# A change to a kernel

A Trainium2 kernel in raw Bass. Each change is traced through the code before it is run; then its result is given, and at the end why.

## The inputs

From the reference program:

~~~python
kernel_name = 'mk_decoder_preln_d1_seqx_r8_b0f0e4'
~~~

The reference program's inputs, by name, type and shape:

~~~text
x: float32 [64, 64, 128]
ctx_1024: float32 [64, 64, 128]
L0_attn_Wv: float32 [128, 128]
L0_attn_bv: float32 [128]
L0_attn_Wo: float32 [128, 128]
L0_attn_bo: float32 [128]
L0_ffn_router_w: float32 [7, 128]
L0_ffn_routing_bias: float32 [7]
L0_ffn_sw1: float32 [352, 128]
L0_ffn_sw2: float32 [128, 352]
L0_ffn_sw3: float32 [352, 128]
L0_ffn_ew1: float32 [7, 352, 128]
L0_ffn_ew2: float32 [7, 128, 352]
L0_ffn_ew3: float32 [7, 352, 128]
~~~

## The kernel

This version passes the check below. Parts that the changes do not touch are left out, as marked.

~~~python
from contextlib import ExitStack
import concourse.bass as bass
from concourse import mybir
P = 128
D = 128
S = 64
B = 64
H = 16
DK = D // H
NB = P // S
U = B // NB
G = 2
HG = H // G
HP = H // 2
E = 7
NE = E + 1
I = 352
NTOK = B * S
CH = 3
LAST = I - (CH - 1) * P
SLOTS = (NTOK + E * (P - 1)) // P
NROW = 4
HALF = D + 2
ROW = 2 * HALF
WT, TOK = D, D + 1
LATE = 20
END = 4
EARLY = 4
SPLIT = 8
# ... lines 30 to 35 stand in the diff
NOWHERE = 1.0e6
EPS = 1e-5
KNEE = 8.0
# ... lines 39 to 44 left out
def build(nc, x, ctxk, ctxv, wv, bv, wo, bo, rw, rb, wup, wdn, ident, hmask, tri, small, tokens, out):
    ctx = ExitStack()
    with ctx:
        def sb(name, shape, dt=F32):
            return ctx.enter_context(nc.sbuf_tensor(name, shape, dt))
        sems = {}
        def sem(name):
            if name not in sems:
                sems[name] = ctx.enter_context(nc.semaphore(name))
            return sems[name]
# ... lines 55 to 58 left out
        rows_all = sb("rows_all", [P, U, ROW])
        h_all = rows_all[:, :, 0:D]
        meta = rows_all[:, :, WT:HALF]
        x_all = rows_all[:, :, HALF:HALF + D]
        spare = ring[:, SLOTS * ROW:]
        rest = spare[:, 0:380]
        early_up = [spare[:, 380 + CH * P * i:380 + CH * P * (i + 1)] for i in range(2)]
        early_y = [spare[:, 380 + 2 * CH * P + D * i:380 + 2 * CH * P + D * (i + 1)] for i in range(EARLY)]
        hT_all = sb("hT_all", [P, U, D])
        wup_sb = sb("wup_sb", [P, NE, 2 * I])
# ... lines 69 to 71 left out
        rw_sb = sb("rw_sb", [P, VW])
# ... lines 73 to 81 left out
        rb_sb = sb("rb_sb", [P, E])
        id_sb = sb("id_sb", [P, P])
# ... lines 84 to 91 left out
        mhalf = sb("mhalf", [P, 2])
# ... lines 93 to 95 left out
        mv = [sb(f"mv{i}", [P, 3, 2]) for i in range(2)]
# ... lines 97 to 100 left out
        xn = {k: sb(f"xn_{k}", [P, D]) for k in "ps"}
# ... lines 102 to 105 left out
        v_s = [sb(f"v_s{i}", [P, 2 * 2 * P]) for i in range(2)]
# ... lines 107 to 115 left out
        half_spread = lambda b, n: spread[S * b:S * (b + 1), 4 * n:4 * (n + 1), S * b:S * (b + 1)].rearrange(
            "p d (h q) -> p d h q", h=H)
# ... lines 118 to 125 stand in the diff
        ps_o = {"s": bank[4], "x": bank[5]}
        ps_wT = {k: ps_o[k][:, 0:G * P].rearrange("p (g q) -> p g q", g=G) for k in "sx"}
# ... lines 128 to 139 stand in the diff
        token = [sb(f"token{i}", [P, 1], I32) for i in range(NROW)]
        routed_rows = sb("routed_rows", [P, END, D])
# ... lines 142 to 144 left out
        wtile = [sb(f"wtile{i}", [P, 2 * I]) for i in range(2)]
        gT = [sb(f"gT{i}", [P, CH, P]) for i in range(2)]
        ps_gate = [bank[0], bank[1]]
        ps_up = [bank[2], bank[3]]
        ps_y = [bank[6][:, 0:D], bank[7][:, 0:D]]
        ps_fhT = [bank[4][:, 0:P], bank[5][:, 0:P]]
        rt = {n: sb(f"rt_{n}", [P, U, E]) for n in ("l", "cl", "q", "pr", "t", "ml", "key", "eq", "oh")}
        r1 = {n: sb(f"r1_{n}", [P, U]) for n in ("max", "win", "q", "p", "tw", "rtw", "c1", "pos")}
# ... lines 153 to 159 left out
        def down_weights(eng, c, experts, name):
            rows = slice(0 if c < CH - 1 else P - LAST, P)
# ... lines 162 to 164 left out
        def at(unit):
            return unit + 1
        def steps(eng, body, n, head, tail, turn=2):
            for t in range(head):
                body(t, t % turn)
            with eng.Fori(0, (n - head - tail) // turn) as i:
                for k in range(turn):
                    body(i * turn + (head + k), (head + k) % turn)
            for t in range(n - tail, n):
                body(t, t % turn)
# ... lines 175 to 184 stand in the diff
                body(t, u, lambda k: 0 <= u[k] < U)
        def wait_apart(eng, *waits):
# ... lines 187 to 202 left out
        hs_dram = nc.dram_tensor("sorted_rows", (SLOTS * P, ROW), F32, kind="Internal").ap()
        hs_halves = hs_dram.rearrange("r (k c) -> (r k) c", k=2)
# ... lines 205 to 208 left out
        def _(sp):
# ... lines 210 to 220 left out
            def cross_keys(c, heads):
                units = slice(CHUNK * c, CHUNK * (c + 1))
                place = slice(CHUNK * (c % 2), CHUNK * (c % 2 + 1))
                for g in range(G):
                    for h in heads:
                        rows = slice(S * g + DK * h, S * g + DK * (h + 1))
# ... lines 227 to 234 left out
            def cross_values(u):
                if u >= RING:
                    sp.wait_ge(sem("x_pv"), G * (u - RING + 1))
                for h2 in range(2):
                    rows = slice(S * h2, S * (h2 + 1))
# ... lines 240 to 251 left out
                    sp.wait_ge(sem("s_on"), at(u["out"]))
# ... lines 253 to 281 left out
            def prefill_of_step(t):
                first, last = [min(max(s - 6, 0), U - 6) + min(max(s - 14, 0), SLOTS - U + 6) for s in (t, t + 1)]
# ... lines 284 to 295 left out
            sp.wait_ge(sem("h_sent"), 16 * (U - LATE))
# ... lines 297 to 325 left out
        def _(pool):
# ... lines 327 to 334 left out
            nc.gpsimd.memset(rw_sb[:, E:VW], 0.0).then_inc(sem("pad_zero"), 1)
# ... lines 336 to 355 left out
                    pool.wait_ge(sem("s_mv"), at(u["q"]))
                    if u["q"] >= 1:
                        pool.wait_ge(sem("s_qT"), u["q"])
                    nc.gpsimd.tensor_scalar(xn["s"][:], x_all[:, u["q"], :], mv[i][:, 0, 0:1], None,
                                            ALU.subtract).then_inc(sem("s_xn"), 1)
# ... lines 361 to 364 left out
                        pool.wait_ge(sem("x_mv"), at(u["st_x"]))
# ... lines 366 to 369 left out
                        pool.wait_ge(sem("x_xn"), u["st_x"] - 1)
# ... lines 371 to 377 left out
                    pool.wait_ge(sem("s_mv"), at(u["q"]))
# ... lines 379 to 401 left out
                    pool.wait_ge(sem("x_on"), at(u["on_x"]))
# ... lines 403 to 415 left out
            def root_s(t, u):
                i = t % 2
                pool.wait_ge(sem("s_mv"), at(u))
                pool.wait_ge(sem("s_rs"), u)
                nc.gpsimd.tensor_scalar(ve[:, 0:1], mv[i][:, 0, 1:2], EPS, float(DK), ALU.add, ALU.mult).then_inc(sem("s_ve"), 1)
                pool.wait_ge(sem("x_exp"), G * (u - 1))
                pool.wait_ge(sem("s_ve"), at(u))
                nc.gpsimd.tensor_tensor(rs[i][:, 0:1], ve[:, 0:1], mhalf[:, 0:1], ALU.pow).then_inc(sem("s_rs"), 1)
            def add_x(u):
                pool.wait_ge(sem("x_on"), at(u))
                nc.gpsimd.tensor_tensor(x_all[:, u, :], x_all[:, u, :],
                                        on["x"][:].rearrange("p a c d -> p (a c d)"), ALU.add).then_inc(sem("x_x"), 1)
            def finish_x(t, u):
                i = t % 2
                pool.wait_ge(sem("x_mv"), at(u))
                nc.gpsimd.tensor_scalar(ve[:, 1:3], mv[i][:, 1:3, 1], EPS, None, ALU.add).then_inc(sem("px_ve"), 1)
                pool.wait_ge(sem("p_xn"), U)
                pool.wait_ge(sem("x_xn"), u - 1)
                nc.gpsimd.tensor_scalar(nmean[i][:, 1:3], mv[i][:, 1:3, 0], -1.0, None, ALU.mult).then_inc(sem("px_mean"), 1)
                pool.wait_ge(sem("px_ve"), px_turn(t))
                nc.gpsimd.tensor_tensor(rs[i][:, 1:3], ve[:, 1:3], mhalf[:], ALU.pow).then_inc(sem("px_rs"), 1)
                pool.wait_ge(sem("px_rs"), px_turn(t))
                pool.wait_ge(sem("px_mean"), px_turn(t))
                normed("x", t, u, h_all[:, u, :], None)
            pool.wait_ge(sem("p_xn"), U)
# ... lines 441 to 456 stand in the diff
            root_s(35, U - 1)
            finish_x(35, U - 4)
# ... lines 459 to 496 stand in the diff
                pause(pieces)
                pieces += 1
# ... lines 499 to 503 left out
            def put(s, p):
                wait_apart(pool, ("f_y", at(s + FIRST)))
                put_rows(p)
            for s in range(PATCHED):
                pool.wait_ge(sem("f_y"), at(s + FIRST))
                pool.wait_ge(sem(f"c_x{s}"), 16)
                nc.gpsimd.tensor_tensor(yrow[s][:], yrow[s][:], hs_all[:, s, HALF:HALF + D], ALU.add).then_inc(sem("patched"), 1)
# ... lines 511 to 520 left out
        def _(pe):
# ... lines 522 to 528 left out
            def scores(k, u, q, keys):
                if u >= 1:
                    pe.wait_ge(sem(f"{k}_prT"), G * u)
                for g, b in ((0, 0), (1, 1), (0, 1), (1, 0)):
                    last = nc.tensor.matmul(ps_s[k][g][S * b:S * (b + 1), :], q[S * g:S * (g + 1), S * b:S * (b + 1)],
                                            keys[S * g:S * (g + 1), b, :, :].rearrange("p h k -> p (h k)"),
                                            start=True, stop=True)
                last.then_inc(sem(f"{k}_sc"), 1)
            def turn(k, u, g):
                pe.wait_ge(sem(f"{k}_exp"), G * u + g + 1)
                for i in range(4):
                    last = nc.tensor.transpose(ps_s[k][g][:, i * P:(i + 1) * P],
                                               pr[k][:, g, 2 * i:2 * i + 2, :].rearrange("p h k -> p (h k)"), id_sb[:])
                last.then_inc(sem(f"{k}_turn"), 1)
            def weigh(k, u, g, values):
# ... lines 544 to 546 left out
                for b in range(NB):
                    for i in range(4):
                        pair = NB * (4 * g + i) + b
                        last = nc.tensor.matmul(ps_wT[k][VW * i:VW * (i + 1), g, S * b:S * (b + 1)],
                                                values[:, VW * pair:VW * (pair + 1)],
                                                prT[k][:, g, i, S * b:S * (b + 1)], start=True, stop=True,
                                                tile_position=(0, VW * i))
                last.then_inc(sem(f"{k}_pv"), 1)
            def turn_back(k, u):
                pe.wait_ge(sem(f"{k}_oe"), at(u))
                for g in range(G):
                    last = nc.tensor.transpose(ps_w[k][:, P * g:P * (g + 1)], oT[k][:, g, :], id_sb[:])
                last.then_inc(sem(f"{k}_ot"), 1)
            def turn_rows(n):
                pe.wait_ge(sem("x_xn"), HT_BATCHES[n][-1] + 1)
# ... lines 562 to 586 stand in the diff
            def cross_scores(u):
                if u % CHUNK == 0:
# ... lines 589 to 595 left out
            def turn_output(u):
# ... lines 597 to 601 left out
                nc.tensor.transpose(ps_oT, orow[u % 2][:], id_sb[:]).then_inc(sem("s_oT"), 1)
            def project(u):
                pe.wait_ge(sem("s_onT"), at(u))
                nc.tensor.matmul(ps_wo, onT[:], wo_sb[:], start=True, stop=True).then_inc(sem("s_wo"), 1)
            def body(t, u, live):
# ... lines 607 to 610 left out
                if live("proj"):
                    pe.wait_ge(sem("p_xnT"), at(u["proj"]))
                    for b in range(NB):
                        for j in range(4):
                            h2, k = j // 2, S * b + VW * (j % 2)
                            last = nc.tensor.matmul(
# ... lines 617 to 620 left out
                    for j in range(4):
                        rows = slice(VW * j, VW * (j + 1))
                        last = nc.tensor.matmul(ps_pT[rows, :], wv_sb[:, rows], xnT[:], start=True, stop=True, tile_position=(0, VW * j))
# ... lines 624 to 626 left out
                    pe.wait_ge(sem("prepared"), 2)
# ... lines 628 to 669 left out
            def project_last(n):
                pe.wait_ge(sem("pad_zero"), 3)
                pe.wait_ge(sem(f"z_spread{n}"), 2)
                for d in range(4 * n, 4 * (n + 1)):
                    last = nc.tensor.matmul(ps_last, spread[:, d, :], wo_turn[:, d, :], start=(d == 0), stop=(d == DK - 1))
                if n == 1:
                    last.then_inc(sem("s_wo"), 1)
            def scores_last():
                pe.wait_ge(sem("r_hTall"), 1)
                pe.wait_ge(sem("x_q"), U)
                scores("s", U, qT, kx[:, (U - 1) % RING, :, :, :])
            def weigh_last(g):
# ... lines 682 to 687 stand in the diff
            query(U - 2)
            turn_rows(1)
# ... lines 690 to 692 left out
            turn_rows(2)
            cross_weighed(U - 3)
            pe.wait_ge(sem("r_hTall"), 2)
# ... lines 696 to 702 stand in the diff
            pe.wait_ge(sem("x_prT"), G * (U - 1) - 1)
            turn_rows(4)
            cross_weighed(U - 2)
            turn("s", U, 1)
            turn_back("x", U - 2)
            turn_rows(5)
# ... lines 709 to 735 stand in the diff
                else:
                    pe.wait_ge(sem("f_g"), at(n) - EARLY)
                if isinstance(n, int) and 2 <= n < EARLY + 2:
                    pe.wait_ge(sem("y_out"), at(n) - 2)
                elif not early_unit(n):
                    pe.wait_ge(sem("f_y"), at(n) - 2)
# ... lines 742 to 756 stand in the diff
            pe.wait_ge(sem("l_router"), N_ROUTER)
            pe.wait_ge(sem("chosen"), 1)
            by_et = rt["oh"][:].rearrange("p u e -> p e u")
            nc.tensor.matmul(ps_pre, tri_sb[:, 0, :], by_et, start=True, stop=True)
            nc.tensor.matmul(ps_tot, tri_sb[:, 1, :], by_et, start=True, stop=True).then_inc(sem("counted"), 1)
            for n in range(EARLY):
                down(n, n % 2, E)
                if n + 3 < EARLY + 2:
                    early_bank(n + 3)
# ... lines 766 to 775 stand in the diff
                if not early_unit(s):
                    pe.wait_ge(sem("f_hT"), at(s) - 2)
                nc.tensor.transpose(ps_fhT[p], fx[p][:], id_sb[:]).then_inc(sem("c_hT"), 1)
            def routed_up(s, p):
                pe.wait_ge(sem("c_w"), at(s))
                pe.wait_ge(sem("f_hT"), at(s))
                up(s + FIRST, p, wtile[p][:], fhT[p][:])
            def routed(s, p):
                tail = isinstance(s, int)
                down(s + FIRST, p, expert_of(s, mybir.EngineType.PE))
# ... lines 786 to 794 left out
            pe.wait_ge(sem("l_w"), 16 * (E + CH))
# ... lines 796 to 808 left out
        def _(act):
# ... lines 810 to 815 left out
            def exp(k, t, u, g):
# ... lines 817 to 819 left out
                nc.scalar.activation(pr[k][:, g, :, :], pr[k][:, g, :, :], ACT.Exp,
                                     scale=rs[t % 2][:, 0:1] if k == "x" else float(DK) ** -0.5).then_inc(sem(f"{k}_exp"), 1)
# ... lines 822 to 826 left out
            def evicted(k, u):
                act.wait_ge(sem(f"{k}_pv"), G * at(u))
                if u >= 1:
                    act.wait_ge(sem(f"{k}_ot"), u)
                nc.scalar.copy(oT[k][:], ps_wT[k]).then_inc(sem(f"{k}_oe"), 1)
            def bulk_of_step(t):
# ... lines 833 to 835 left out
                if t in x_steps:
                    first = RING + 4 + 2 * x_steps.index(t)
# ... lines 838 to 847 left out
            def turned_rows(n):
                act.wait_ge(sem("r_hT"), n + 1)
                units = HT_BATCHES[n]
                nc.scalar.copy(hT_all[:, units[0]:units[-1] + 1, :].rearrange("p u d -> p (u d)"),
                               hT_bank[n][:, 0:P * len(units)]).then_inc(sem("r_hTall"), 1)
            def query(u):
                act.wait_ge(sem("s_qT"), at(u))
# ... lines 855 to 862 left out
            def body(t, u, live):
# ... lines 864 to 878 left out
                if live("proj"):
                    if u["proj"] >= 2:
                        act.wait_ge(sem("s_pv"), G * (u["proj"] - 1))
                    for h2 in range(2):
                        rows = slice(S * h2, S * (h2 + 1))
                        last = nc.scalar.copy(v_s[u["proj"] % 2][rows, :].rearrange("p (a b e) -> p b a e", a=HP, b=NB)[:, :, :, DK * h2:DK * (h2 + 1)],
# ... lines 885 to 898 left out
                if live("xT"):
# ... lines 900 to 903 left out
                    nc.scalar.copy(xnT[:], ps_xT).then_inc(sem("p_xnT"), 1)
                if t == 1:
                    act.wait_ge(sem("vx_zero"), 1)
                    for h2 in range(2):
                        ones = sums_of(vx[:, :, :].rearrange("p u c -> p (u c)"), h2)
                        nc.scalar.activation(ones, zero[S * h2:S * (h2 + 1), 0:1].unsqueeze(2).broadcast_to(list(ones.shape)),
                                             ACT.Exp).then_inc(sem("vx_ready"), 1)
                if t == 2:
                    nc.scalar.copy(kx_second, zero[:, 0:1].broadcast_to([P, CHUNK * NB * HG * S])).then_inc(sem("kx_zero1"), 1)
                if live("q"):
                    exp("x", t, u["q"], 1)
            phase_a(body, last=LAST_FULL)
            def exp_last(g):
# ... lines 917 to 925 stand in the diff
            query(U - 2)
            turned_rows(1)
            query(U - 1)
            turned_rows(2)
            evicted("x", U - 3)
            turned_rows(3)
            exp("x", U + 2, U - 2, 0)
            exp("x", U + 2, U - 2, 1)
            exp_last(0)
            turned("x", U - 2, 0)
# ... lines 936 to 956 stand in the diff
                    act.wait_ge(sem("early_g"), at(n) - 2)
                nc.scalar.copy(early_up[p], ps_up[p][:, 0:CH * P]).then_inc(sem("up_out"), 1)
# ... lines 959 to 975 stand in the diff
                nc.scalar.copy(wtile[p][:], wup_sb[:, expert_of(s, mybir.EngineType.Activation), :]).then_inc(sem("c_w"), 1)
            def routed_hT(s, p):
                act.wait_ge(sem("c_hT"), at(s))
                if not early_unit(s):
                    act.wait_ge(sem("f_up"), at(s + FIRST) - 2)
                nc.scalar.copy(fhT[p][:], ps_fhT[p]).then_inc(sem("f_hT"), 1)
            def routed(s, p):
                silu(s + (FIRST + 1), 1 - p)
# ... lines 984 to 987 left out
            act.wait_ge(sem("l_w"), 16 * (E + CH))
# ... lines 989 to 1001 left out
        def _(dve):
            done = [0]
            def link(ins):
                done[0] += 1
                ins.then_inc(sem("chain"), 1)
                dve.wait_ge(sem("chain"), done[0])
# ... lines 1008 to 1012 left out
            def mean_variance(k, t, u):
                dve.wait_ge(sem(f"{k}_st"), at(u))
                dve.wait_ge(sem("mv_set"), 2)
                if k == "s" and u >= 2:
                    dve.wait_ge(sem("s_ve"), u - 1)
                    dve.wait_ge(sem("s_xn"), u - 1)
                if k != "s" and t >= 2:
                    dve.wait_ge(sem("px_ve"), px_turn(t - 2))
                    dve.wait_ge(sem("px_mean"), px_turn(t - 2))
                nc.vector.bn_aggr(mv[t % 2][:, NORM[k], :], st[k][:]).then_inc(sem(f"{k}_mv"), 1)
# ... lines 1023 to 1025 left out
            def maxima(k, u):
                dve.wait_ge(sem(f"{k}_sc"), at(u))
                nc.vector.tensor_reduce(mx[k][:], both(k), AX.X, ALU.max).then_inc(sem(f"{k}_mx"), G)
            def soften_both(k, u):
                dve.wait_ge(sem(f"{k}_mx"), G * at(u))
                if u >= 1:
                    dve.wait_ge(sem(f"{k}_turn"), G * u)
                nc.vector.tensor_tensor(pr[k][:], both(k), mx[k][:].unsqueeze(3).broadcast_to([P, G, HG, S]),
                                        ALU.subtract).then_inc(sem(f"{k}_sub"), G)
# ... lines 1035 to 1041 left out
            def invert(k, u):
                dve.wait_ge(sem(f"{k}_ot"), at(u))
                nc.vector.reciprocal(rden[k][:], weighed(k)[:, :, 1, :, 0]).then_inc(sem(f"{k}_rden"), 1)
# ... lines 1045 to 1053 left out
            def body(t, u, live):
# ... lines 1055 to 1087 left out
                if t == 1:
# ... lines 1089 to 1091 left out
                    nc.vector.tensor_reduce(gmask[:], id_sb[:].rearrange("p (g r) -> p g r", r=H), AX.X, ALU.add).then_inc(sem("prepared"), 1)
# ... lines 1093 to 1097 left out
                    nc.vector.tensor_copy(bvrows_sb[:].rearrange("p (b h r) -> p b h r", b=NB, h=H),
                                          bvh[:, :].unsqueeze(1).unsqueeze(3).broadcast_to([P, NB, H, S // H])).then_inc(sem("prepared"), 1)
                if t == 2:
                    dve.wait_ge(sem("l_second"), N_SECOND)
                    dve.wait_ge(sem("bias"), 1)
                    nc.vector.tensor_tensor(obias[:], ps_bias, bo_sb[:], ALU.add).then_inc(sem("obias"), 1)
            phase_a(body, last=LAST_FULL)
            def residual(u, ps):
                dve.wait_ge(sem("p_xb"), at(u))
                dve.wait_ge(sem("s_wo"), at(u))
                nc.vector.tensor_tensor(x_all[:, u, :], ps, x_all[:, u, :], ALU.add).then_inc(sem("s_x"), 1)
                dve.wait_ge(sem("s_x"), at(u))
                moments("s", u)
# ... lines 1111 to 1116 left out
                soften("s", U, g)
            def turned_last(g):
# ... lines 1119 to 1145 stand in the diff
            normalise("x", U - 3)
            turned_last(0)
            moments_x(U - 3)
            mean_variance("x", 36, U - 3)
            turned_last(1)
# ... lines 1151 to 1158 stand in the diff
            dve.wait_ge(sem("s_on"), at(U))
            nc.vector.tensor_tensor(x_all[:, U - 1, :], x_all[:, U - 1, :], on["s"][:].rearrange("p a c d -> p (a c d)"),
# ... lines 1161 to 1176 stand in the diff
                nc.vector.scalar_tensor_tensor(
                    x_all[:, n, :], early_y[n] if early else ps_y[p], r1["c1"][:, n:n + 1] if isinstance(n, int) else r1["c1"][:, bass.ds(n, 1)],
                    x_all[:, n, :], ALU.mult, ALU.add).then_inc(sem("f_y"), 1)
            def b_step(n, k):
                gated(n + 1, (k + 1) % 2)
                if not first_unit(n):
                    shared_row(n - 1, (k - 1) % 2)
# ... lines 1184 to 1194 stand in the diff
            link(nc.vector.tensor_scalar(rt["q"][:], rt["q"][:], 1.0, None, ALU.add))
            nc.vector.tensor_scalar(rt["ml"][:], rt["cl"][:], KNEE, None, ALU.min)
            link(nc.vector.tensor_scalar(rt["t"][:], rt["q"][:], Q_KNEE, Q_KNEE, ALU.min, ALU.subtract))
            link(nc.vector.scalar_tensor_tensor(rt["key"][:], rt["t"][:], -8.0, rt["ml"][:], ALU.mult, ALU.add))
            link(nc.vector.tensor_reduce(r1["max"][:], rt["key"][:], AX.X, ALU.max))
            link(nc.vector.tensor_tensor(rt["eq"][:], rt["key"][:], bce(r1["max"][:, :]), ALU.is_ge))
            link(nc.vector.tensor_tensor(rt["t"][:], rt["eq"][:], bcu(first_wins), ALU.mult))
            link(nc.vector.tensor_reduce(r1["win"][:], rt["t"][:], AX.X, ALU.max))
            nc.vector.tensor_tensor(rt["oh"][:], rt["t"][:], bce(r1["win"][:, :]), ALU.is_equal).then_inc(sem("chosen"), 1)
            dve.wait_ge(sem("chosen"), 1)
            weights = [
                lambda: nc.vector.tensor_tensor(rt["pr"][:], rt["q"][:], rt["oh"][:], ALU.mult),
# ... lines 1207 to 1224 left out
                lambda: nc.vector.tensor_tensor(flat(et["pos"][:]), flat(et["incl"][:]), ps_pre, ALU.add),
                lambda: nc.vector.tensor_tensor(et["pos"][:], et["pos"][:], rt["oh"][:].rearrange("p u e -> p e u"), ALU.mult),
                lambda: nc.vector.tensor_reduce(r1["pos"][:], et["pos"][:].rearrange("p e u -> p u e"), AX.X, ALU.add)]
            nc.vector.tensor_copy(meta[:, :, 1], tok_sb[:])
            AHEAD = 5
            for k in range(-AHEAD, len(places)):
                if k == 0:
                    dve.wait_ge(sem("counted"), 1)
                    dve.wait_ge(sem("pad_zero"), 2)
# ... lines 1234 to 1237 left out
                if k + AHEAD < len(weights):
                    if k + AHEAD > 0:
                        dve.wait_ge(sem("weight_steps"), k + AHEAD)
# ... lines 1241 to 1251 stand in the diff
            shared_row(2, 0)
            shared_row(3, 1)
            for n in range(EARLY + 1, PEEL):
                b_step(n, n)
            link(nc.vector.tensor_tensor_scan(e1["ctiles"][:], e1["tiles"][:], et["pad"][:, 0, 0:E], 0.0, ALU.add, ALU.add))
            link(nc.vector.tensor_tensor(se_cmp[:], slot_no.unsqueeze(2).broadcast_to([P, SLOTS, E]),
# ... lines 1258 to 1266 stand in the diff
                    dve.wait_ge(sem("c_hT"), at(s) - 2)
                nc.vector.tensor_copy(fx[p][:], hs_all[:, s, 0:D]).then_inc(sem("c_fx"), 1)
            def routed_row(s, p, q, put):
                if put is not None:
                    dve.wait_ge(sem(f"c_put{q}"), put)
                nc.vector.tensor_copy(token[q][:], hs_all[:, s, TOK:HALF])
                dve.wait_ge(sem("f_down"), at(s + FIRST))
                if isinstance(s, int) and s < PATCHED:
                    nc.vector.tensor_scalar(yrow[q][:], ps_y[p], hs_all[:, s, WT:TOK], None, ALU.mult).then_inc(sem("f_y"), 1)
                else:
                    if isinstance(s, int) and s < SPLIT:
                        dve.wait_ge(sem(f"c_x{s}"), 16)
                    nc.vector.scalar_tensor_tensor(yrow[q][:], ps_y[p], hs_all[:, s, WT:TOK], hs_all[:, s, HALF:HALF + D],
                                                   ALU.mult, ALU.add).then_inc(sem("f_y"), 1)
                dve.wait_ge(sem("f_y"), at(s + FIRST))
# ... lines 1282 to 1356 left out
~~~

## The check

Each version is built for the chip and then run in the instruction-level simulator with its race detector on. The run must end, and the outputs must be finite and agree with the reference within bounds. A version can fail by a data race, a semaphore race, a deadlock, NaN or inf, wrong values, a read of memory that it has not written, or a refusal by the build. The simulator fills memory that was never written with NaN and refuses most reads of bytes that still belong to an earlier tile.

## Change 1, to the kernel above

~~~diff
--- before.py
+++ after.py
@@ -30,6 +30,7 @@
 PATCHED = 4
 RING = 8
 CHUNK = 4
+TILED = 28
 FIRST = U - END
 VW = 2 * 2 * DK
 K_DIRECT = 1
@@ -118,8 +119,9 @@
         half_source = lambda b, n: on["s"][S * b:S * (b + 1), :, :, 4 * n:4 * (n + 1)].rearrange(
             "p a c d -> p d (a c)").unsqueeze(3).broadcast_to([S, 4, H, 4])
         half_mask = lambda b: gmask[S * b:S * (b + 1), 4 * b:4 * (b + 1)].unsqueeze(1).unsqueeze(1).broadcast_to([S, 4, H, 4])
-        lgT = v_s[0]
-        ve_last, rs_last = sb("ve_last", [P, 1]), sb("rs_last", [P, 1])
+        lgT = v_s
+        ve_last = [sb(f"ve_last{i}", [P, 1]) for i in range(2)]
+        rs_last = [sb(f"rs_last{i}", [P, 1]) for i in range(2)]
         psum = ctx.enter_context(nc.psum_tensor("psum", [P, 8, 512], F32))
         bank = [psum[:, i, :] for i in range(8)]
         ps_s = {"s": [bank[0], bank[1]], "x": [bank[2], bank[3]]}
@@ -128,12 +130,13 @@
         ps_w = {k: ps_o[k][:, G * P:] for k in "sx"}
         ps_xT = ps_pT = bank[6][:, 0:P]
         ps_v = bank[6][:, P:2 * P]
-        ps_qT = ps_oT = ps_wo = ps_bias = bank[7][:, 0:P]
         ps_last = bank[4][:, 0:P]
         ps_lgT = bank[7]
-        ps_lg = bank[5].rearrange("p (i j c) -> p j i c", i=4, j=4)
-        hT_bank = [bank[0], bank[6], bank[4], bank[6], bank[2], bank[3], bank[0], bank[2], bank[3], bank[2]]
-        ps_r = bank[6][:, 512 - U * E:].rearrange("p (u e) -> p u e", e=E)
+        ps_lg = [bank[5][:, 0:4 * VW * n].rearrange("p (i j c) -> p j i c", i=4, j=n) if n == 4 else
+                 bank[6][:, 0:4 * VW * n].rearrange("p (i j c) -> p j i c", i=4, j=n) for n in (4, 3)]
+        hT_bank = [bank[0], bank[6], bank[4], bank[6], bank[2], bank[3], bank[1], bank[3], bank[1]]
+        ps_qT = ps_oT = ps_wo = ps_bias = bank[7][:, 0:P]
+        ps_r = bank[4][:, 512 - (U - TILED) * E:].rearrange("p (u e) -> p u e", e=E)
         place = sb("place", [P, U], I32)
         place_h = sb("place_h", [P, U - LATE], I32)
         place_x = sb("place_x", [P, U - LATE], I32)
@@ -175,10 +178,9 @@
         LAG = {"norm": 0, "xT": 0, "proj": 1, "S_s": 1, "soft_s": 2, "out": 3, "xb": 3, "q": 4, "pv_x": 5, "on_x": 6, "st_x": 7}
         LAST_LAG = max(LAG.values())
         px_turn = lambda t: t + 1
-        HT_BATCHES = [range(4 * n, 4 * n + 4) for n in range(7)] + [range(28, 30), range(30, 31), range(31, 32)]
+        HT_BATCHES = [range(4 * n, 4 * n + 4) for n in range(7)] + [range(28, 30), range(30, 32)]
         FIRST_HT = 33
         LAST_FULL = U + LAG["soft_s"]
-        TILED = 16
         def phase_a(body, first=0, last=U + LAST_LAG):
             for t in range(first, last):
                 u = {k: t - d for k, d in LAG.items()}
@@ -441,16 +443,6 @@
             nc.gpsimd.tensor_tensor(x_all[:, U - 1, :], x_all[:, U - 1, :], obias[:], ALU.add).then_inc(sem("p_xb"), 1)
             pool.wait_ge(sem("s_sc"), U)
             nc.gpsimd.memset(spread, 0.0).then_inc(sem("pad_zero"), 1)
-            pool.wait_ge(sem("s_on"), U)
-            pool.wait_ge(sem("prepared"), 2)
-            pool.wait_ge(sem("pad_zero"), 3)
-            for n in range(2):
-                nc.gpsimd.tensor_tensor(half_spread(1, n), half_source(1, n), half_mask(1), ALU.mult).then_inc(sem(f"z_spread{n}"), 1)
-            for n in range(2):
-                pool.wait_ge(sem(f"z_spread{n}"), 2)
-            pool.wait_ge(sem("s_mv"), U - 1)
-            pool.wait_ge(sem("s_qT"), U - 2)
-            nc.gpsimd.tensor_scalar(xn["s"][:], x_all[:, U - 2, :], mv[0][:, 0, 0:1], None, ALU.subtract).then_inc(sem("s_xn"), 1)
             add_x(U - 4)
             root_s(34, U - 2)
             finish_x(34, U - 5)
@@ -459,38 +451,41 @@
             add_x(U - 3)
             finish_x(36, U - 3)
             add_x(U - 2)
-            finish_x(37, U - 2)
-            pool.wait_ge(sem("z_ve"), 1)
-            nc.gpsimd.tensor_tensor(rs_last[:], ve_last[:], mhalf[:, 0:1], ALU.pow).then_inc(sem("z_rs"), 1)
-            for n in range(EARLY):
+            for u in range(U - 2, U):
+                pool.wait_ge(sem("z_ve"), u - (U - 3))
+                nc.gpsimd.tensor_tensor(rs_last[u % 2][:], ve_last[u % 2][:], mhalf[:, 0:1], ALU.pow).then_inc(sem("z_rs"), 1)
+            for n in range(EARLY - 1):
                 g = gT[n % 2][:].rearrange("p c q -> p (c q)")
                 pool.wait_ge(sem("f_act"), at(n))
                 pool.wait_ge(sem("up_out"), at(n))
                 nc.gpsimd.tensor_tensor(g, g, early_up[n % 2], ALU.mult).then_inc(sem("early_g"), 1)
             pool.wait_ge(sem("x_xn"), U)
             pool.wait_ge(sem("weight_steps"), N_WEIGHT)
-            pool.wait_ge(sem("placed"), 3)
             pool.wait_ge(sem("prefilled"), 16 * (SLOTS + 4))
+            pool.wait_ge(sem("placed"), 1)
             def scatter(table, where, n, rows, name):
                 pool.indirect_dma_start(
                     out=table, out_offset=bass.IndirectOffsetOnAxis(ap=where[:, n:n + 1], axis=0),
                     in_=rows, in_offset=None).then_inc(sem(name), 16)
             def pause(k):
-                if k >= 1:
-                    pool.wait_ge(sem("paused"), k)
-                nc.gpsimd.memset(rest[:, 0:P], 0.0).then_inc(sem("paused"), 1)
+                if k % 2 == 1:
+                    if k >= 2:
+                        pool.wait_ge(sem("paused"), k // 2)
+                    nc.gpsimd.memset(rest[:, 0:P], 0.0).then_inc(sem("paused"), 1)
             pieces = 0
             halves = 0
             for n in range(LATE):
+                while halves * LATE < (n + 1) * (U - LATE):
+                    scatter(hs_halves, place_h, halves, rows_all[:, LATE + halves, 0:HALF], "h_sent")
+                    pause(pieces)
+                    pieces += 1
+                    halves += 1
+                if n == 0:
+                    pool.wait_ge(sem("placed"), 3)
                 pool.wait_ge(sem("f_y"), at(n))
                 scatter(hs_dram, place, n, rows_all[:, n, :], "b_sent")
                 pause(pieces)
                 pieces += 1
-                while halves < (n + 1) * (U - LATE) // LATE:
-                    scatter(hs_halves, place_h, halves, rows_all[:, LATE + halves, 0:HALF], "h_sent")
-                    pause(pieces)
-                    pieces += 1
-                    halves += 1
             for n in range(LATE, FIRST):
                 pool.wait_ge(sem("f_y"), at(n))
                 scatter(hs_halves, place_x, n - LATE, rows_all[:, n, HALF:ROW], "x_sent")
@@ -562,25 +557,32 @@
                 for k, unit in enumerate(HT_BATCHES[n]):
                     last = nc.tensor.transpose(hT_bank[n][:, P * k:P * (k + 1)], h_all[:, unit, :], id_sb[:])
                 last.then_inc(sem("r_hT"), 1)
-            def route_tiled():
-                pe.wait_ge(sem("r_hTall"), 4)
+            def route_tiled(k):
+                first, n = ((0, 4), (4, 3))[k]
+                pe.wait_ge(sem("r_hTall"), first + n)
                 pe.wait_ge(sem("pad_zero"), 2)
                 pe.wait_ge(sem("x_q"), U)
-                for j in range(4):
+                if k == 1:
+                    pe.wait_ge(sem("r_lgT"), 1)
+                for j in range(n):
                     last = nc.tensor.matmul(ps_lgT[VW * j:VW * (j + 1), :], rw_sb[:],
-                                            hT_all[:, 4 * j:4 * (j + 1), :].rearrange("p u d -> p (u d)"),
+                                            hT_all[:, 4 * (first + j):4 * (first + j + 1), :].rearrange("p u d -> p (u d)"),
                                             start=True, stop=True, tile_position=(0, VW * j))
                 last.then_inc(sem("r_tiled"), 1)
-            def turn_logits():
-                pe.wait_ge(sem("r_lgT"), 1)
-                pe.wait_ge(sem("x_on"), U - 1)
+            def turn_logits(k):
+                rows = VW * (4, 3)[k]
+                pe.wait_ge(sem("r_lgT"), k + 1)
+                if k == 0:
+                    pe.wait_ge(sem("x_on"), U - 1)
                 for i in range(4):
-                    last = nc.tensor.transpose(bank[5][:, P * i:P * (i + 1)], lgT[:, P * i:P * (i + 1)], id_sb[:])
+                    last = nc.tensor.transpose(bank[5 + k][:, rows * i:rows * (i + 1)], lgT[k][0:rows, P * i:P * (i + 1)],
+                                               id_sb[0:rows, 0:rows])
                 last.then_inc(sem("r_lg"), 1)
             def route(n):
                 pe.wait_ge(sem("r_hTall"), n + 1)
+                pe.wait_ge(sem("s_on"), at(U))
                 for unit in HT_BATCHES[n]:
-                    nc.tensor.matmul(ps_r[:, unit, :], hT_all[:, unit, :], rw_sb[:, 0:E], start=True, stop=True).then_inc(sem("r_r"), 1)
+                    nc.tensor.matmul(ps_r[:, unit - TILED, :], hT_all[:, unit, :], rw_sb[:, 0:E], start=True, stop=True).then_inc(sem("r_r"), 1)
             def query(u):
                 pe.wait_ge(sem("s_xn"), at(u))
                 nc.tensor.transpose(ps_qT, xn["s"][:], id_sb[:]).then_inc(sem("s_qT"), 1)
@@ -682,6 +684,15 @@
                 pe.wait_ge(sem(f"l_vx{(U - 1) % RING}"), V_UNIT * (U // RING))
                 pe.wait_ge(sem("r_hTall"), 3)
                 weigh("s", U, g, vx[:, (U - 1) % RING, :])
+            def up(n, p, weights, tokens):
+                for ps, first, done in ((ps_gate, 0, "f_gate"), (ps_up, I, "f_up")):
+                    for c in range(CH):
+                        start = first + min(c * P, I - P)
+                        last = nc.tensor.matmul(ps[p][:, c * P:(c + 1) * P], weights[:, start:start + P], tokens,
+                                                start=True, stop=True)
+                    last.then_inc(sem(done), 1)
+            def shared_up(n, p):
+                up(n, p, wup_sb[:, E, :], hT_all[:, n, :])
             pe.wait_ge(sem("l_turn"), 16 * (P // H))
             project_last(0)
             project_last(1)
@@ -696,7 +707,7 @@
             turn_rows(3)
             scores_last()
             turn_back("x", U - 3)
-            route_tiled()
+            route_tiled(0)
             turn("x", U - 2, 0)
             turn("x", U - 2, 1)
             turn("s", U, 0)
@@ -709,27 +720,18 @@
             weigh_last(0)
             weigh_last(1)
             turn_rows(6)
-            route(4)
+            turn_rows(7)
             turn_back("s", U)
-            route(5)
-            route(6)
-            turn_logits()
-            turn_rows(7)
+            turn_logits(0)
+            route_tiled(1)
             route(7)
+            pe.wait_ge(sem("l_shared"), 16 * (2 + CH))
+            shared_up(0, 0)
             turn_rows(8)
+            turn_logits(1)
             route(8)
-            turn_rows(9)
-            route(9)
-            pe.wait_ge(sem("l_shared"), 16 * (2 + CH))
             pe.wait_ge(sem("overlap_zero"), 1)
             pe.wait_ge(sem("r_hTall"), len(HT_BATCHES))
-            def up(n, p, weights, tokens):
-                for ps, first, done in ((ps_gate, 0, "f_gate"), (ps_up, I, "f_up")):
-                    for c in range(CH):
-                        start = first + min(c * P, I - P)
-                        last = nc.tensor.matmul(ps[p][:, c * P:(c + 1) * P], weights[:, start:start + P], tokens,
-                                                start=True, stop=True)
-                    last.then_inc(sem(done), 1)
             def down(n, p, expert):
                 if isinstance(n, int) and n < EARLY:
                     pe.wait_ge(sem("early_g"), at(n))
@@ -742,15 +744,12 @@
                 for c in range(CH):
                     last = nc.tensor.matmul(ps_y[p], gT[p][:, c, :], wdn_sb[:, expert, c, :], start=(c == 0), stop=(c == CH - 1))
                 last.then_inc(sem("f_down"), 1)
-            def shared_up(n, p):
-                up(n, p, wup_sb[:, E, :], hT_all[:, n, :])
             def shared(n, p):
                 down(n, p, E)
                 shared_up(n + 2, p)
             def early_bank(n):
                 pe.wait_ge(sem("f_act"), at(n) - 2)
                 pe.wait_ge(sem("up_out"), at(n) - 2)
-            shared_up(0, 0)
             shared_up(1, 1)
             early_bank(2)
             shared_up(2, 0)
@@ -766,10 +765,7 @@
                     shared_up(n + 3, (n + 3) % 2)
             for n in range(EARLY, EARLY + 2):
                 shared(n, n % 2)
-            with pe.Fori(0, (FIRST - EARLY - 6) // 2) as i:
-                for k in range(2):
-                    shared(i * 2 + (EARLY + 2 + k), k)
-            for n in range(FIRST - 4, FIRST - 2):
+            for n in range(EARLY + 2, FIRST - 2):
                 shared(n, n % 2)
             def to_hT(s, p):
                 pe.wait_ge(sem("c_fx"), at(s))
@@ -917,9 +913,10 @@
                 act.wait_ge(sem("s_sub"), G * U + g + 1)
                 act.wait_ge(sem("s_rs"), U)
                 nc.scalar.activation(pr["s"][:, g, :, :], pr["s"][:, g, :, :], ACT.Exp, scale=rs[1][:, 0:1]).then_inc(sem("s_exp"), 1)
-            def logits_out():
-                act.wait_ge(sem("r_tiled"), 1)
-                nc.scalar.copy(lgT[:], ps_lgT).then_inc(sem("r_lgT"), 1)
+            def logits_out(k):
+                rows = VW * (4, 3)[k]
+                act.wait_ge(sem("r_tiled"), k + 1)
+                nc.scalar.copy(lgT[k][0:rows, :], ps_lgT[0:rows, :]).then_inc(sem("r_lgT"), 1)
             turned("x", U - 3, 0)
             turned("x", U - 3, 1)
             turned_rows(0)
@@ -936,21 +933,20 @@
             turned("x", U - 2, 1)
             exp_last(1)
             evicted("x", U - 2)
+            logits_out(0)
             turned_rows(4)
+            evicted("s", U)
             turned_rows(5)
-            evicted("s", U)
             turned_rows(6)
-            logits_out()
-            for n in range(7, len(HT_BATCHES)):
-                turned_rows(n)
+            turned_rows(7)
+            logits_out(1)
+            turned_rows(8)
             def silu(n, p):
                 act.wait_ge(sem("f_gate"), at(n))
                 if not early_unit(n):
                     act.wait_ge(sem("f_down"), at(n) - 2)
                 nc.scalar.activation(gT[p][:].rearrange("p c q -> p (c q)"), ps_gate[p][:, 0:CH * P],
                                      ACT.Silu).then_inc(sem("f_act"), 1)
-            act.wait_ge(sem("clipped"), 1)
-            nc.scalar.activation(rt["q"][:], rt["cl"][:], ACT.Exp, scale=-1.0).then_inc(sem("exped"), 1)
             def up_out(n, p):
                 act.wait_ge(sem("f_up"), at(n))
                 if n >= 2:
@@ -959,17 +955,20 @@
             def y_out(n, p):
                 act.wait_ge(sem("f_down"), at(n))
                 nc.scalar.copy(early_y[n], ps_y[p]).then_inc(sem("y_out"), 1)
+            up_out(0, 0)
+            act.wait_ge(sem("clipped"), 1)
+            nc.scalar.activation(rt["q"][:], rt["cl"][:], ACT.Exp, scale=-1.0).then_inc(sem("exped"), 1)
             for n in range(EARLY):
                 silu(n, n % 2)
-                up_out(n, n % 2)
+                if n >= 1:
+                    up_out(n, n % 2)
                 if n >= 2:
                     y_out(n - 2, n % 2)
             for n in range(EARLY, EARLY + 2):
                 silu(n, n % 2)
                 y_out(n - 2, n % 2)
-            with act.Fori(0, (FIRST - EARLY - 4) // 2) as i:
-                for k in range(2):
-                    silu(i * 2 + (EARLY + 2 + k), k)
+            for n in range(EARLY + 2, FIRST - 2):
+                silu(n, n % 2)
             def tile_weights(s, p):
                 if not early_unit(s):
                     act.wait_ge(sem("f_up"), at(s + FIRST) - 2)
@@ -1119,27 +1118,38 @@
                 dve.wait_ge(sem("s_turn"), G * U + g + 1)
                 dve.wait_ge(sem("s_pv"), G * (U - 1) + g + 1)
                 nc.vector.tensor_copy(prT["s"][:, g, :, :].rearrange("p i q -> p (i q)"), ps_s["s"][g]).then_inc(sem("s_prT"), 1)
+            def centred(t, u):
+                dve.wait_ge(sem("s_mv"), at(u))
+                dve.wait_ge(sem("s_qT"), u)
+                nc.vector.tensor_scalar(xn["s"][:], x_all[:, u, :], mv[t % 2][:, 0, 0:1], None, ALU.subtract).then_inc(sem("s_xn"), 1)
+            def variance_out(t, u):
+                dve.wait_ge(sem("x_mv"), at(u))
+                nc.vector.tensor_scalar(ve_last[u % 2][:], mv[t % 2][:, 2, 1:2], EPS, None, ALU.add).then_inc(sem("z_ve"), 1)
+            def finish_last(t, u):
+                dve.wait_ge(sem("z_rs"), u - (U - 3))
+                nc.vector.tensor_scalar(h_all[:, u, :], x_all[:, u, :], mv[t % 2][:, 2, 0:1], rs_last[u % 2][:, 0:1],
+                                        ALU.subtract, ALU.mult).then_inc(sem("x_xn"), 1)
             moments_x(U - 5)
             invert("s", U - 1)
             normalise("s", U - 1)
+            mean_variance("x", 34, U - 5)
             dve.wait_ge(sem("pad_zero"), 3)
             dve.wait_ge(sem("s_on"), U)
             for n in range(2):
-                nc.vector.tensor_tensor(half_spread(0, n), half_source(0, n), half_mask(0), ALU.mult).then_inc(sem(f"z_spread{n}"), 1)
+                for b in range(NB):
+                    nc.vector.tensor_tensor(half_spread(b, n), half_source(b, n), half_mask(b), ALU.mult).then_inc(sem(f"z_spread{n}"), 1)
             residual(U - 2, ps_wo)
-            mean_variance("x", 34, U - 5)
+            invert("x", U - 4)
             mean_variance("s", 34, U - 2)
-            invert("x", U - 4)
+            centred(34, U - 2)
+            residual(U - 1, ps_last)
             normalise("x", U - 4)
-            residual(U - 1, ps_last)
+            mean_variance("s", 35, U - 1)
+            centred(35, U - 1)
+            maxima("x", U - 2)
             moments_x(U - 4)
-            mean_variance("s", 35, U - 1)
-            dve.wait_ge(sem("s_mv"), U)
-            dve.wait_ge(sem("s_qT"), U - 1)
-            nc.vector.tensor_scalar(xn["s"][:], x_all[:, U - 1, :], mv[1][:, 0, 0:1], None, ALU.subtract).then_inc(sem("s_xn"), 1)
+            soften_both("x", U - 2)
             mean_variance("x", 35, U - 4)
-            maxima("x", U - 2)
-            soften_both("x", U - 2)
             soften_last(0)
             soften_last(1)
             invert("x", U - 3)
@@ -1151,8 +1161,9 @@
             invert("x", U - 2)
             normalise("x", U - 2)
             moments_x(U - 2)
+            mean_variance("x", 37, U - 2)
+            variance_out(37, U - 2)
             invert("s", U)
-            mean_variance("x", 37, U - 2)
             dve.wait_ge(sem("s_rden"), at(U))
             nc.vector.tensor_tensor(on["s"][:], weighed("s")[:, :, 0, :, :], rden["s"][:].unsqueeze(3).broadcast_to([P, HP, 2, DK]),
                                     ALU.mult).then_inc(sem("s_on"), 1)
@@ -1161,16 +1172,20 @@
                                     ALU.add).then_inc(sem("x_x"), 1)
             moments_x(U - 1)
             mean_variance("x", 38, U - 1)
-            dve.wait_ge(sem("x_mv"), U)
-            nc.vector.tensor_scalar(ve_last[:], mv[0][:, 2, 1:2], EPS, None, ALU.add).then_inc(sem("z_ve"), 1)
-            dve.wait_ge(sem("z_rs"), 1)
-            nc.vector.tensor_scalar(h_all[:, U - 1, :], x_all[:, U - 1, :], mv[0][:, 2, 0:1], rs_last[:, 0:1],
-                                    ALU.subtract, ALU.mult).then_inc(sem("x_xn"), 1)
+            variance_out(38, U - 1)
+            finish_last(37, U - 2)
+            finish_last(38, U - 1)
             def gated(n, p):
                 dve.wait_ge(sem("f_act"), at(n))
                 dve.wait_ge(sem("f_up"), at(n))
                 g = gT[p][:].rearrange("p c q -> p (c q)")
                 nc.vector.tensor_tensor(g, g, ps_up[p][:, 0:CH * P], ALU.mult).then_inc(sem("f_g"), 1)
+            def early_gate(n):
+                dve.wait_ge(sem("f_act"), at(n))
+                dve.wait_ge(sem("up_out"), at(n))
+                dve.wait_ge(sem("early_g"), n)
+                g = gT[n % 2][:].rearrange("p c q -> p (c q)")
+                nc.vector.tensor_tensor(g, g, early_up[n % 2], ALU.mult).then_inc(sem("early_g"), 1)
             def shared_row(n, p):
                 early = isinstance(n, int) and n < EARLY
                 dve.wait_ge(sem("y_out" if early else "f_down"), at(n))
@@ -1184,11 +1199,13 @@
             bce = lambda a: a.unsqueeze(2).broadcast_to([P, U, E])
             bcu = lambda a: a.unsqueeze(1).broadcast_to([P, U, E])
             dve.wait_ge(sem("l_router"), N_ROUTER)
-            dve.wait_ge(sem("r_lg"), 1)
-            link(nc.vector.tensor_tensor(rt["l"][:, 0:TILED, :].rearrange("p (j i) e -> p j i e", j=4), ps_lg[:, :, :, 0:E],
-                                         rb_sb[:, :].unsqueeze(1).unsqueeze(1).broadcast_to([P, 4, 4, E]), ALU.add))
+            for k, (first, n) in enumerate(((0, 4), (16, 3))):
+                dve.wait_ge(sem("r_lg"), k + 1)
+                link(nc.vector.tensor_tensor(rt["l"][:, first:first + 4 * n, :].rearrange("p (j i) e -> p j i e", j=n),
+                                             ps_lg[k][:, :, :, 0:E],
+                                             rb_sb[:, :].unsqueeze(1).unsqueeze(1).broadcast_to([P, n, 4, E]), ALU.add))
             dve.wait_ge(sem("r_r"), U - TILED)
-            link(nc.vector.tensor_tensor(rt["l"][:, TILED:, :], ps_r[:, TILED:, :],
+            link(nc.vector.tensor_tensor(rt["l"][:, TILED:, :], ps_r,
                                          rb_sb[:, :].unsqueeze(1).broadcast_to([P, U - TILED, E]), ALU.add))
             nc.vector.tensor_scalar(rt["cl"][:], rt["l"][:], -50.0, 50.0, ALU.max, ALU.min).then_inc(sem("clipped"), 1)
             dve.wait_ge(sem("exped"), 1)
@@ -1241,11 +1258,12 @@
                     weights[k + AHEAD]().then_inc(sem("weight_steps"), 1)
             dve.wait_ge(sem("weight_steps"), len(weights))
             dve.wait_ge(sem("place_steps"), len(places))
+            nc.vector.tensor_scalar(place_h[:], r1["pos"][:, LATE:U], 2.0, None, ALU.mult).then_inc(sem("placed"), 1)
             nc.vector.tensor_copy(place[:], r1["pos"][:]).then_inc(sem("placed"), 1)
-            nc.vector.tensor_scalar(place_h[:], r1["pos"][:, LATE:U], 2.0, None, ALU.mult).then_inc(sem("placed"), 1)
             nc.vector.tensor_scalar(place_x[:], r1["pos"][:, LATE:U], 2.0, 1.0, ALU.mult, ALU.add).then_inc(sem("placed"), 1)
             PEEL = 6
             shared_row(0, 0)
+            early_gate(EARLY - 1)
             gated(EARLY, 0)
             shared_row(1, 1)
             gated(EARLY + 1, 1)
@@ -1258,9 +1276,8 @@
                                          e1["ctiles"][:, :].unsqueeze(1).broadcast_to([P, SLOTS, E]), ALU.is_ge))
             link(nc.vector.tensor_reduce(se_f[:], se_cmp[:], AX.X, ALU.add))
             nc.vector.tensor_scalar(slot_expert[:], se_f[:], float(E - 1), None, ALU.min).then_inc(sem("experts"), 1)
-            with dve.Fori(0, (FIRST - PEEL - 2) // 2) as i:
-                for k in range(2):
-                    b_step(i * 2 + (PEEL + k), PEEL + k)
+            for n in range(PEEL, FIRST - 2):
+                b_step(n, n)
             def routed_in(s, p, landed):
                 dve.wait_ge(sem(f"c_row{p}"), landed)
                 if not early_unit(s):
~~~

### Trace

1. Hunks, in order.
- `TILED = 28` replaces 16. `lgT` becomes both `v_s` tiles; `ve_last` and `rs_last` become pairs.
- PSUM: `ps_lg` lies in bank 5 (n=4) and bank 6 (n=3). `hT_bank` becomes banks 0,6,4,6,2,3,1,3,1. `ps_r` moves to bank 4, columns 484:512.
- `HT_BATCHES` ends with range(28,30), range(30,32), so nine batches.
- Pool: spreads, the `xn["s"]` subtraction and `finish_x(37, U - 2)` go; `rs_last` twice; three early gates; the scatter order and `pause` change.
- PE: `route_tiled(k)`, `turn_logits(k)`, `route` waiting on `s_on`; the tail list is reordered; `up` moves earlier; Fori is unrolled.
- Act: `logits_out(k)`, reordered tail, `up_out(0, 0)` ahead of the Exp.
- DVE: `centred`, `variance_out`, `finish_last`, `early_gate`, four spreads, two logit adds, `placed` reordered.

2. Constants. NB=2, U=32, DK=8, VW=32, FIRST=28, LATE=20. `ps_r` holds 4*7=28 columns ending at 512. `ps_lg[1]` uses 4*32*3=384 columns. `lgT[k]` is 512 wide. Transposing `lgT[1][0:96, ...]` needs a 96x96 identity and gives [128, 96] at `96*i`; column `(i j c)` then means unit 16+4j+i, matching `rt["l"][:, 16:28]` as `(j i)`. Shapes close.

3. Bank 7, twice. Does `route_tiled(1)` overwrite logits that Act has not copied? It has `pe.wait_ge(sem("r_lgT"), 1)`, set by `logits_out(0)`. The first use waits `x_q` at U, which follows the last query. Closed.

4. Bank 5 and bank 6. `turn_logits(0)` waits `x_on` at 31, the normalise of unit 30, the last reader of bank 5. `turn_logits(1)` writes bank 6 after the `r_hTall` 4 demanded, through `route_tiled(1)`, by 7; batches 1 and 3 are copied by then. `down(0)` into bank 6 comes after `pe.wait_ge(sem("chosen"), 1)`, and `chosen` follows the DVE reads. Closed.

5. Bank 4 for `ps_r`. `route` waits `s_on` at 33; that increment is on the final `on["s"]` operation, which reads `weighed("s")`. Nothing printed reads bank 4 for attention afterwards. Closed.

6. The reused hT banks. `turn_rows(n)` contains only `pe.wait_ge(sem("x_xn"), HT_BATCHES[n][-1] + 1)`, then the transposes: it has no wait for the bank being free. Each reuse thus depends on the neighbours on PE. The sequence is now: turn_rows(4) bank 2, cross_weighed(U - 2), turn("s", U, 1), turn_back("x", U - 2), turn_rows(5) bank 3, weigh_last(0), weigh_last(1), turn_rows(6) bank 1, turn_rows(7) bank 3, turn_back("s", U), turn_logits(0), route_tiled(1), route(7), shared_up(0,0), turn_rows(8) bank 1.
- Batch 8 over batch 6 in bank 1: `route_tiled(1)` waits `r_hTall` at 4+3=7, so `turned_rows(6)` is done. Fine.
- Batch 7 over batch 5 in bank 3: the reader is `turned_rows(5)`, whose completion is `r_hTall` = 6. The first PE wait of 6 or more is the 7 in `route_tiled(1)`, which is after `turn_rows(7)`. The removed lines `route(4)`, `route(5)`, `route(6)` carried waits of 5, 6 and 7 before the old `turn_rows(7)`.

7. Can something else order it? Act's tail is `evicted("x", U - 2)`, `logits_out(0)`, `turned_rows(4)`, `evicted("s", U)`, `turned_rows(5)`. `evicted` waits `s_pv` at G*33=66, which only `weigh_last(1)` reaches. So the Act read of bank 3, columns 0:512, starts only after `weigh_last(1)` has finished. PE next runs four transposes of batch 6 and reaches `turn_rows(7)`, two transposes into bank 3, columns 0:256.

8. Is `x_xn` at 30 a hidden edge? Unit 29 is finished by `finish_x(36, U - 3)` on Pool, from `add_x(U - 3)` and `mean_variance("x", 36, U - 3)`. On DVE that variance stands before `turned_last(1)`, hence before `weigh_last(1)`. `finish_x` waits `x_mv`, `p_xn`, `x_xn` at 28, and the px semaphores. None comes from Act's `turned_rows(5)` or anything after it. `turn_rows(6)` needs `x_xn` at 28, met earlier still.

The hidden lines 544 to 546 belong to `weigh`. A wait there cannot require `r_hTall` 6, because Act reaches `turned_rows(5)` only after `evicted("s", U)`, which needs that same weigh to be complete; such a wait would be a deadlock. `weigh_last` itself asks only `r_hTall` 3.

9. So the PE write of bank 3 and the Act read of bank 3 are unordered. Act must do `evicted("s", U)` first, and PE needs only batch 6, so the write is likely to land before or during the copy. The Trainium skill's PSUM page says two engines on one bank and quadrant at once raise a collision. A late copy would also give batch 5 rows of units 28 and 29.

10. Remaining places. Deadlock: `turn_back("s", U)` needs `evicted("s", U)`, which needs PE work already issued; `route_tiled(1)` needs `turned_rows(6)`; `logits_out(1)` follows `turned_rows(7)`. No cycle. `mean_variance("x", 38, ...)` waits px at 37, supplied by `finish_x(36)`. `z_ve` 1 and 2 feed `z_rs` 1 and 2.

11. `early_g`: Pool makes 1 to 3, `early_gate(3)` waits 3 and makes 4, which `down(3)` needs. DVE arrives there after `shared_row(0, 0)`, whose `y_out` 1 needs only `down(0)`. Closed.

12. `lgT[1]` is `v_s[1]`: Act writes it after `r_tiled` 2, a matmul later in PE order than the last self-attention weigh, and the skill's TensorE page says matmuls complete in order. Scatter: `place_h` is written first and `placed` 1 covers it; the loop sends `halves*20 < (n+1)*12`, one at n=0, twelve by n=19. `pause` at k=3 waits `paused` 1, which k=1 made. Closed.

13. `shared_up(0, 0)` in banks 0 and 2 is after `r_hTall` 7, so batch 4 is copied; its operand unit 0 is long in `hT_all`. Closed.

14. Weighing: one fault, and no schedule orders the two accesses to bank 3; no printed deadlock or refusal precedes it. The forecast is a data race in PSUM bank 3 between `turn_rows(7)` and `turned_rows(5)`, with wrong values only a consequence of it.

Verdict before the run: it fails with a data race (chance of passing: 5 in 100).

### Result

The version failed with a data race.

~~~text
PsumBankConflict: PSUM bank conflict (core 0): PE WRITE(psum) and the earlier Activation READ(psum) both use PSUM bank 3, partitions 0-31, and nothing orders them: the earlier instruction is Activation instruction #550 and engine PE is only synchronized with Activation instructions through #546.
Prior Instruction I-7523 : ACT TensorCopy wait:S[r_hT]>=6 out=[dt.float32@hT_all_set+2560:[[4096, 128], [1, 512]]] in=[dt.float32@psum_set+1536:[[4096, 128], [1, 512]]]  update:S[r_hTall]++1
Current Instruction I-5289 :  PE Matmult wait:S[x_xn]>=30 out=[dt.float32@psum_set+1536:[[4096, 128], [1, 128]]] in=[dt.float32@id_sb_set:[[128, 128], [1, 128]], dt.float32@rows_all_set+7280:[[8320, 128], [1, 128]]] start_tensor_calc=True stop_tensor_calc=True is_transpose=True tile_size=(128, 128) tile_position=(0, 0) 
~~~

## Trying a fix

Step 6 of the trace found this fault. The PE write waiting `x_xn` at 30 is `turn_rows(7)`; Activation #550, waiting `r_hT` at 6, is `turned_rows(5)`. Both use bank 3, and PE is synchronized with Activation only through #546. `r_hTall` at 6 must precede the write.

~~~diff
--- before.py
+++ after.py
@@ -721,4 +721,5 @@
             weigh_last(1)
             turn_rows(6)
+            pe.wait_ge(sem("r_hTall"), 6)
             turn_rows(7)
             turn_back("s", U)
~~~

The sixth `r_hTall` increment ends the bank 3 copy, so the new write follows it. Activation reaches that copy after `evicted("s", U)`, which needs `weigh_last(1)`, already issued, and `turn_rows(5)` is earlier still, so the wait closes no cycle. The other printed bank reuses recount as ordered. The remaining risk is a second fault in the large change, likely at left-out lines such as aliases of `early_up`. Chance of passing: 83 in 100.

The patched version passed the check.

The patched version passed the simulator check, though it was not run on a chip. The added wait cures the fault. The overlap of `turn_rows(7)` with Act's copy of batch 5 that it removes is the fault itself. As the wait stands ahead of `turn_back("s", U)` in PE's order, it also holds that step behind the copy. Moving `turn_rows(7)` between `route_tiled(1)`, whose wait is 7, and `route(7)` would also order the write. The forecast's "The other printed bank reuses recount as ordered" rests partly on left-out lines, such as 690 to 692 before `turn_rows(2)`.

## Why change 1 failed

The rule is that PE and Act may not use one PSUM bank and quadrant unordered; it is in the message and the PSUM page. Before the change `hT_bank[7]` was `bank[2]`, last used by batch 4, and `route(4)` already waited for that copy. On a chip, which does not arbitrate, overlapping accesses raise `PSUM_COLLISION` and mostly give wrong reads; a write before the copy also harms. Whether timing brings either about was not run.

The trace in hindsight. The forecast was right, and by the real cause. Steps 6 to 8 decided it.

Step 11 is false in "whose `y_out` 1 needs only `down(0)`": `y_out(0)` stands on Act behind `silu(2)` and `up_out(2)`, so it also needs `f_gate` 3 and `f_up` 3. That work is issued without `early_gate(3)`, so the step's conclusion stands.

Step 9 is false in "PE needs only batch 6": `turn_rows(7)` also waits for `x_xn` 30, as step 8 itself says. Of its guess that the write lands before or during the copy, "before" is not borne out either, since the message lists the Act read as the earlier instruction. The missing order is the fault whichever comes first.

Step 3 rested on a left-out line for what sets `x_q`, and step 8 partly on the hidden lines of `weigh`. The pass of the patched version is consistent with the clearances of steps 10 to 13, in the simulator only.

To carry over. When a change moves transposes to other PSUM banks and removes matmuls that waited on the copies, list each bank's previous reader and find what now orders its copy before the reuse: a wait on the writing engine for that copy, or a chain of waits that leads back to it.
